# A change to a kernel

A Trainium2 kernel in Tile. Each change is traced through the code before it is run; then its result is given, and at the end why.

## The kernel

This version passes the check below. Parts that the changes do not touch are left out, as marked.

~~~python
from contextlib import ExitStack, nullcontext
import concourse.bass as bass
import concourse.tile as tile
from concourse import mybir
from concourse.masks import make_identity
from concourse._compat import with_exitstack
F32 = mybir.dt.float32
F32R = mybir.dt.float32r
BF16 = mybir.dt.bfloat16
I32 = mybir.dt.int32
U8 = mybir.dt.uint8
AF = mybir.ActivationFunctionType
ALU = mybir.AluOpType
AX = mybir.AxisListType
PSUM = bass.MemoryType.PSUM
P = 128
D = 256
NB = 32
S = 64
GB = 4
NG = NB // GB
NH = 16
NW = 12
NE = 3
BIG = 1.0e30
def f32(ap):
    return ap.bitcast(F32) if ap.dtype == F32R else ap
class View:
    def __init__(self, root, path, ap):
        self.root, self.path, self.ap = root, path, ap
    def _step(self, name, p, k):
        return View(self.root, self.path + ((name, p, k),), getattr(self.ap, name)(*p, **k))
    def __getitem__(self, key):
        return self._step("__getitem__", (key,), {})
    def rearrange(self, *p, **k):
        return self._step("rearrange", p, k)
    def unsqueeze(self, *p):
        return self._step("unsqueeze", p, {})
    def broadcast_to(self, *p):
        return self._step("broadcast_to", p, {})
    def bitcast(self, *p):
        return self._step("bitcast", p, {})
    @property
    def dtype(self):
        return self.ap.dtype
    @property
    def shape(self):
        return self.ap.shape
    def real(self):
        v = self.root.real()
        for name, p, k in self.path:
            v = getattr(v, name)(*p, **k)
        return v
class Root:
    def __init__(self, slot, tiles, ap, psum):
        self.slot, self.tag, self.tiles, self.bufs, self.psum = slot, slot[1], tiles, len(tiles), psum
        self.at = None
        self.view = View(self, (), ap)
    def real(self):
        return self.tiles[self.at]
class Op:
    pass
class Plan:
    RING = {"pj": 40}
    def __init__(self, engines):
        self.engines = engines
        self.ops, self.on, self.due, self.extra = [], False, 0.0, []
        self.scratch = None
        self.n = 0
        self.tiles, self.early, self.turns, self.named = {}, {}, {}, {}
    def tile(self, pool, key, shape, dt, tag, name, bufs, psum=False):
        if psum and not self.on:
            return pool.tile(shape, dt, tag=tag, name=name, bufs=bufs)
        slot = (key, tag)
        tiles = self.tiles.get(slot)
        if tiles is None:
            tiles = self.tiles[slot] = [pool.tile(shape, dt, tag=f"{tag}_{i}", name=f"{tag}_{i}", bufs=1) for i in range(bufs)]
            self.early[slot] = []
        assert tuple(tiles[0].shape) == tuple(shape) and tiles[0].dtype == dt, (slot, shape)
        if not self.on:
            r = Root(slot, tiles, None, psum)
            r.at = self.turns[slot] = (self.turns.get(slot, -1) + 1) % bufs
            self.early[slot] = [x for x in self.early[slot] if x.at != r.at] + [r]
            self.named[tiles[r.at].tensor.name if hasattr(tiles[r.at], "tensor") else tiles[r.at].name] = r
            return r.real()
        if self.scratch is None:
            import concourse.bacc as bacc
            self.scratch = bacc.Bacc("TRN2", target_bir_lowering=False, num_devices=1)
        self.n += 1
        ap = self.scratch.dram_tensor(f"s{self.n}", tuple(shape), dt, kind="ExternalInput").ap()
        return Root(slot, tiles, ap, psum).view
    def give(self, key, tag, tiles):
        self.tiles[key, tag], self.early[key, tag] = tiles, []
    def engine(self, key):
        plan = self
        class Engine:
            def __getattr__(self, method):
                f = getattr(plan.engines[key], method)
                def call(*p, **k):
                    if not plan.on:
                        return f(*p, **k)
                    o = Op()
                    o.key, o.method, o.p, o.k, o.due, o.extra = key, method, p, k, plan.due, plan.extra
                    plan.extra = []
                    plan.ops.append(o)
                return call
        return Engine()
    @staticmethod
    def is_ap(x):
        return isinstance(x, View) or isinstance(x, bass.AP)
    def place(self, x):
        ap = x.ap if isinstance(x, View) else x
        root = x.root if isinstance(x, View) else self.named.get(ap.tensor.name)
        steps = [tuple(s) for s in ap.ap]
        f = steps[0][0] or 1
        n = steps[0][1]
        p0, f0 = ap.offset // f, ap.offset % f
        ext = sum((c - 1) * abs(s) for s, c in steps[1:]) + 1
        return (root or ap.tensor.name, root, p0, p0 + n, f0, f0 + ext)
    def ends(self, o):
        k = dict(o.k)
        p = list(o.p)
        outs = [p[0]] if p and self.is_ap(p[0]) else []
        rest = p[1:]
        for name, x in k.items():
            if name in ("out", "accum_out"):
                outs.append(x)
            elif self.is_ap(x):
                rest.append(x)
        return outs, [x for x in rest if self.is_ap(x)]
    def cost(self, o):
        outs, ins = o.outs, o.ins
        width = lambda x: max(1, self.size(x))
        w = width(outs[0])
        if o.key == "T":
            if o.method == "transpose":
                return 0.11, 0.25, (1, 1)
            l, r = ins[0], ins[1]
            k_, m_ = l.shape[0], self.size(l)
            rows = 4 if k_ <= 32 else 2 if k_ <= 64 else 1
            cols = 4 if m_ <= 32 else 2 if m_ <= 64 else 1
            n_ = self.size(r)
            if l.dtype == F32:
                return max(n_ * 1.67e-3, 0.1 if rows * cols == 1 else 0) / (rows * cols), 0.3, (rows, cols)
            return max(n_ * 0.418e-3, 0.12 if rows * cols == 1 else 0) / (rows * cols), 0.25, (rows, cols)
        if o.key == "S":
            return 0.06, 2.2, None
        w = max([w] + [width(x) for x in ins])
        if o.key == "V":
            if o.method == "reciprocal":
                return 0.16 + w * 6e-3, 0.05, None
            if w <= 16:
                return 0.17, 0.05, None
            fast = o.method in ("tensor_copy", "tensor_scalar") and not any(isinstance(x, View) and x.root.psum for x in ins)
            return 0.14 + w * (0.55e-3 if fast else 1.05e-3), 0.05, None
        if o.key == "A":
            gelu = any(x == AF.Gelu_apprx_tanh for x in o.p)
            exp = any(x == AF.Exp or x == AF.Square for x in o.p)
            return 0.115 + w * 0.92e-3 + (0.1 if any(self.is_ap(x) for n, x in o.k.items() if n in ("bias", "scale")) else 0), 0.1, "gelu" if gelu else "exp" if exp else None
        if o.method == "memset":
            return 0.1 + w * 0.85e-3, 0.05, None
        if w <= 16:
            return 0.5, 0.05, None
        three = len([x for x in ins if width(x) > 1]) > 1
        return 0.08 + w * (2.3e-3 if three and not self.repeats(ins[1]) else 1.95e-3), 0.05, None
    @staticmethod
    def repeats(x):
        ap = x.ap if isinstance(x, View) else x
        return any(s == 0 for s, _ in list(ap.ap)[-1:])
    @staticmethod
    def size(x):
        n = 1
        for c in x.shape[1:]:
            n *= c
        return n
    def go(self):
        self.on = False
        atoms = self.link()
        for a_ in self.order(atoms):
            for o in a_.ops:
                real = lambda x: x.real() if isinstance(x, View) else x
                getattr(self.engines[o.key], o.method)(*[real(x) for x in o.p], **{k: real(x) for k, x in o.k.items()})
        self.ops = []
# ... lines 184 to 217 left out
    def order(self, atoms):
# ... lines 219 to 241 left out
        for at in atoms:
            at.wait = len(at.before)
            at.at = 0.0
            at.urgent = at.due - (3.0 if at.key in "VA" and any(isinstance(x, View) and x.root.psum for o in at.ops for x in o.ins) else 0.0)
# ... lines 246 to 331 left out
def mk_kernel(ctx: ExitStack, tc: tile.TileContext, a: dict, out: bass.AP):
    nc = tc.nc
    plan = Plan(dict(V=nc.vector, A=nc.scalar, G=nc.gpsimd, T=nc.tensor, S=nc.sync))
    V, A, G, T, SY = [plan.engine(k) for k in "VAGTS"]
    last, fixed = {}, [False, None]
    def ordered(i):
        if fixed[0] and i.engine in (nc.vector.engine, nc.scalar.engine, nc.gpsimd.engine, nc.tensor.engine, fixed[1]) and ("DMA" not in type(i).__name__ or i.engine == fixed[1]):
            if i.engine in last:
                tc.add_manual_dep(i, last[i.engine], mybir.DependencyInfo(mybir.DependencyClass.NoSync, mybir.DependencyReason.DATA), reason="order")
            last[i.engine] = i.name
    nc.push_inst_callback(ordered)
    pool = lambda name, bufs=1, **k: ctx.enter_context(tc.tile_pool(name=name, bufs=bufs, **k))
# ... lines 344 to 350 left out
    def nm(s):
        cnt[0] += 1
        return f"{s}_{cnt[0]}"
    def ct(shape, dt, tag):
        return const.tile(shape, dt, tag=tag, name=tag)
    def wt(shape, dt, tag, bufs=2):
        if cur["boot"]:
            if tag == "kfm":
                return boot[:, 1024:1536].rearrange("p (k t) -> p k t", t=P)
            if tag == "z" and "z1" in bootz:
                return boot[:, 0:512].rearrange("p (k t) -> p k t", k=2)
            o = {"xTh": 0, "xTl": 512, "qfm": 1536, "craw": 2048, "z": 2048}.get(tag)
            if o is None:
                return small.tile(shape, dt, tag=tag + "b", name=nm(tag), bufs=1)
            v = (bootx if dt == F32R else boot)[:, o:o + 512]
            return v.rearrange("p (k t) -> p k t", k=2)
        return plan.tile(cur["w"], "w", shape, dt, tag, nm(tag), bufs)
# ... lines 368 to 370 left out
    def lt(shape, dt, tag, bufs=2):
        return cur["l0"].tile(shape, dt, tag=tag, name=nm(tag), bufs=bufs)
    def ps(tag, bufs):
        return plan.tile(pcur["p"], "p", [P, 512], F32, tag, nm(tag), bufs, True)
    def pj():
        if pcur["pj"] == 0:
            return ps("pt", 3)
        return ps("pj", 4)
    def mm(o, l, r, start, stop):
        T.matmul(o, l, r, start=start, stop=stop)
    psl0 = tc.tile_pool(name="psl0", bufs=2, space=PSUM)
# ... lines 382 to 396 left out
    vecs = ct([P, a["vecs"].shape[1]], F32, "vecs")
    def vec(name):
        c, n = vec_cols[name]
        return vecs[:, c:c + n]
    def split(hi, lo, src):
        V.tensor_copy(hi, src)
        V.tensor_tensor(lo, src, f32(hi), ALU.subtract)
    def load_unit(w, key, slot, ap, rows=None, mul=None, biases=(), then=None):
        cur["rawn"] += 1
        if cur["raws"] == 2 or cur["rawn"] % 2:
            raw = plan.tile(wraw, "r", [P, 2, D], F32, "wraw", nm("wraw"), 2)
        else:
            raw = wraws[cur["rawn"] // 2 % (cur["raws"] - 2)]
        SY.dma_start(raw, ap.rearrange("(k p) n -> p k n", p=P))
        yield
        for fn in biases:
            fn(raw)
        t = plan.tile(wpool if slot < NW else cur["w"], "ww", [P, 2, 2, D], F32R, f"w{slot}", nm("w"), 1)
        if rows is not None:
            for k in range(2):
                if mul is None:
                    V.tensor_scalar(raw[:, k], raw[:, k], rows[:, k:k + 1], None, ALU.mult)
                else:
                    V.tensor_scalar(raw[:, k], raw[:, k], rows[:, k:k + 1], mul, ALU.mult, ALU.mult)
        elif mul is not None:
            V.tensor_scalar(raw, raw, mul, None, ALU.mult)
        V.tensor_copy(t[:, 0], raw)
        G.tensor_tensor(t[:, 1], raw, f32(t[:, 0]), ALU.subtract)
        w[key] = (t[:, 0], t[:, 1])
        if then:
            then()
        yield
    def bias_f(dst, bvec, base=None):
        def fn(raw):
            for oc in range(2):
                p_ = pj()
                for k in range(2):
                    mm(p_[:, 0:1], raw[:, k, oc * P:(oc + 1) * P], bvec[:, k:k + 1], k == 0, k == 1)
                if base is not None:
                    V.tensor_tensor(dst[:, oc:oc + 1], p_[:, 0:1], base[:, oc:oc + 1], ALU.add)
                else:
                    V.tensor_copy(dst[:, oc:oc + 1], p_[:, 0:1])
        return fn
    def load_row(base):
        rr = plan.tile(small, "s", [1, D], F32, "rr", nm("rr"), 1)
        SY.dma_start(rr, base.rearrange("(o n) -> o n", o=1))
        return rr
    def bias_row(dst, bvec, base=None):
        def fn(raw):
            p_ = pj()
            for k in range(2):
                bb = plan.tile(small, "s", [P, P], F32, "bb", nm("bb"), 2)
                V.tensor_copy(bb, bvec[:, k:k + 1].broadcast_to([P, P]))
                mm(p_[:, 0:D], bb, raw[:, k, :], k == 0, k == 1 and base is None)
            if base is not None:
                mm(p_[:, 0:D], ones[0:1, :], load_row(base), False, True)
            V.tensor_copy(dst, p_[:, 0:D])
        return fn
    def spread_row(dst, base):
        p_ = pj()
        mm(p_[:, 0:D], ones[0:1, :], load_row(base), True, True)
        V.tensor_copy(dst, p_[:, 0:D])
    x4 = a["x"].rearrange("(g n) c s -> g n c s", n=2)
    c4 = a["ctx"].rearrange("(g n) c s -> g n c s", n=2)
    def l0_load(pr):
        xd = lt([P, 2, D], F32, "xd", 2)
        cd = lt([P, 2, D], F32, "cd", 2)
        xt = lt([P, D], F32, "xt", 2)
        for t, src in ((xd, x4), (cd, c4)):
            for hf in range(2):
                SY.dma_start(t[hf * 64:hf * 64 + 64], src[pr].rearrange("n c s -> c n s"))
            if pr == 0 and t is xd:
                SY.dma_start(vecs, a["vecs"])
        SY.dma_start(xt, x4[pr].rearrange("n c s -> (n c) s"))
        return xd, cd, xt
    l0c = tc.tile_pool(name="l0c", bufs=1)
    l0cpool = l0c.__enter__()
    c0 = lambda shape, dt, tag: l0cpool.tile(shape, dt, tag=tag, name=tag)
    l0p = tc.tile_pool(name="l0", bufs=2)
    cur["l0"] = l0p.__enter__()
    def setup_view(i, o):
        return vbds[i].rearrange("p b h d -> p (b h d)")[0:64, o * 512:(o + 1) * 512]
# ... lines 479 to 482 left out
    GT = c0([P, 2, P], F32, "GT")
    MT = c0([P, 512], F32, "MT")
# ... lines 485 to 494 left out
    def fold_g():
        p_ = pj()
        for hp in range(4):
            for e in range(2):
                h, r, j = 2 * hp + e, hp % 2, hp // 2
                mm(p_[r * 64:r * 64 + 64, j * P + e * 64: j * P + e * 64 + 64], wq0[:, h, :], wk0[:, h, :], True, True)
        A.activation(GT.rearrange("p j m -> p (j m)"), p_[:, 0:256], AF.Copy, scale=0.125)
    def bias0():
        p_ = pj()
        for hp in range(4):
            for e in range(2):
                h = 2 * hp + e
                mm(p_[e * 64:e * 64 + 64, hp:hp + 1], wk0[:, h, :], bq0[:, h:h + 1], True, True)
        A.activation(bT, p_[:, 0:4], AF.Copy, scale=0.125)
    def fold_m():
        p_ = pj()
        for r in range(2):
            for h in range(8):
                mm(p_[r * 64:r * 64 + 64, h * 64:(h + 1) * 64], wv0[:, h, :], wo0[:, h, :], True, True)
        V.tensor_copy(MT, p_)
    def const0():
        p_ = pj()
        for half in range(2):
            for h in range(8):
                mm(p_[half * 64:half * 64 + 64, 0:1], wo0[:, h, :], bv0[:, h:h + 1], h == 0, h == 7)
        V.tensor_tensor(cst0, p_[:, 0:1], vec("L0_bo"), ALU.add)
# ... lines 521 to 528 left out
    bq3 = ct([P, 2], F32, "bq3")
    bk3 = ct([P, 2], F32, "bk3")
    bv3 = ct([P, 2], F32, "bv3")
    bq3c = ct([P, 2], F32, "bq3c")
# ... lines 533 to 536 left out
    def weights1(w):
        return [load_unit(w, "k", 0, a["L1_WkT"], rows=g1, biases=[bias_f(bk1, vec("L1_ln_beta"))]),
                load_unit(w, "v", 1, a["L1_WvT"], rows=g1, biases=[bias_f(bv1, vec("L1_ln_beta"))]),
                load_unit(w, "q", 2, a["L1_WqT"], mul=0.25),
                load_unit(w, "o", 3, a["L1_WoT"], rows=gate, biases=[bias_row(row1, bv1)],
                          then=lambda: V.tensor_scalar(row1, row1, gt, None, ALU.mult))]
    def weights2(w):
        return [load_unit(w, "k", 4, a["L2_wk"]), load_unit(w, "v", 5, a["L2_wv"]),
                load_unit(w, "q", 6, a["L2_q_w"], mul=1.0 / 16, then=lambda: G.tensor_scalar(bq2, vec("L2_q_b"), 1.0 / 16, None, ALU.mult)),
                load_unit(w, "o", 7, a["L2_out_w"], biases=[bias_row(row2, vec("L2_bv"), a["L2_out_b"])])]
    def weights2m(w):
        return [load_unit(w, f"1{j}", 8 + j, a["L2_mlp_w1"][:, j * D:(j + 1) * D], rows=vec("L2_postnorm_w")) for j in range(4)] + \
               [load_unit(w, f"2{j}", (12, 13, 2, 3)[j], a["L2_mlp_w2"][j * D:(j + 1) * D], then=(lambda: spread_row(row2m, a["L2_mlp_b2"])) if j == 0 else None)
                for j in range(4)]
    s1, sb1 = vec("L3_ln1_s"), vec("L3_ln1_b")
    def weights3s(w):
        return [load_unit(w, "k", 0, a["L3_wk"], rows=s1, biases=[bias_f(bk3, sb1, vec("L3_bk"))]),
                load_unit(w, "v", 1, a["L3_wv"], rows=s1, biases=[bias_f(bv3, sb1, vec("L3_bv"))]),
                load_unit(w, "q", 4, a["L3_wq"], rows=s1, mul=0.25, biases=[bias_f(bq3, sb1, vec("L3_bq"))],
                          then=lambda: V.tensor_scalar(bq3, bq3, 0.25, None, ALU.mult)),
                load_unit(w, "o", 6, a["L3_w_ao"], biases=[bias_row(row3a, bv3, a["L3_b_ao"])])]
    def weights3c(w):
        return [load_unit(w, "k", 5, a["L3_wkc"]), load_unit(w, "v", 7, a["L3_wvc"]),
                load_unit(w, "q", 8, a["L3_w_q"], rows=vec("L3_ln2_s"), mul=0.25, biases=[bias_f(bq3c, vec("L3_ln2_b"), vec("L3_b_q"))],
                          then=lambda: V.tensor_scalar(bq3c, bq3c, 0.25, None, ALU.mult)),
                load_unit(w, "o", 9, a["L3_w_co"], biases=[bias_row(row3c, vec("L3_bvc"), a["L3_b_co"])])]
    def weights3m(w):
        return [load_unit(w, f"1{j}", 10 + j, a["L3_w1"][:, j * D:(j + 1) * D], rows=vec("L3_ln3_s"),
                          biases=[bias_f(b13[:, 2 * j:2 * j + 2], vec("L3_ln3_b"), vec("L3_b1")[:, 2 * j:2 * j + 2])]) for j in range(4)] + \
               [load_unit(w, f"2{j}", j, a["L3_w2"][j * D:(j + 1) * D], then=(lambda: spread_row(row3m, a["L3_b2"])) if j == 0 else None)
                for j in range(4)]
    mrows = ct([P, 16, 64], BF16, "mrow")
# ... lines 569 to 574 left out
    def masks():
# ... lines 576 to 590 left out
        for i in range(2):
            SY.dma_start(m3[i * 64:(i + 1) * 64], a["mask3"])
        V.tensor_scalar(c3, m3, -1.0, 10000.0, ALU.add, ALU.mult)
        A.activation(gt, vec("L1_gate"), AF.Tanh)
        V.tensor_copy(gate, gt.broadcast_to([P, 2]))
        fixed[0] = was
    def rsqrt(dst, var, n, eps):
        t = plan.tile(small, "s", [P, n], F32, "rsq", nm("rsq"), 3)
        V.tensor_scalar(t, var, eps, None, ALU.add)
        G.tensor_tensor(dst, t, nhalf[:, 0:n], ALU.pow)
    def pair():
        return pcur["p"].tile([P, 2, 512], F32, tag="sc", name=nm("sc"), bufs=2)
    def l0_stats(pr, loaded=None):
        xd, cd, xt = loaded or l0_load(pr)
        st = lt([P, 2, 6], F32, "st0")
        mv = lt([P, 2, 2], F32, "mv0")
        for n in range(2):
            V.bn_stats(st[:, n], xd[:, n])
            V.bn_aggr(mv[:, n], st[:, n])
        e, E = ("G", G) if pr else ("V", V)
        sq = lt([P, 2], F32, "sq0")
        E.tensor_tensor(sq, mv[:, :, 0], mv[:, :, 0], ALU.mult)
        E.tensor_tensor(mv[:, :, 1], mv[:, :, 1], sq, ALU.add)
        return dict(xd=xd, cd=cd, xt=xt, mv=mv, T=[None] * 4, U=[us[(pr * 2 + n) % 4] for n in range(2)])
    def l0_norm(pr, s):
# ... lines 616 to 621 left out
        var = lt([P, 2], F32, "var0")
# ... lines 623 to 625 left out
        rstd = lt([P, 2], F32, "rstd0")
# ... lines 627 to 632 left out
        for n in range(2):
            E.tensor_scalar(xd[:, n], xd[:, n], sA[:, n:n + 1], sB[:, n:n + 1], ALU.mult, ALU.add)
    def two():
        return ps("pt", 3), ps("pt", 3)
    def l0_queries(s, j):
# ... lines 638 to 649 left out
    def l0_values(s, n):
        p_ = two()
        for kh in range(2):
            r = slice(kh * 64, kh * 64 + 64)
            mm(p_[kh], s["cd"][r, n, kh * P:kh * P + P], MT[r], True, True)
        s["post"] = [lambda: A.copy(s["U"][n][:, 0], p_[0]), lambda: V.tensor_copy(s["U"][n][:, 1], p_[1])]
    def l0_evict(s, i):
        s["post"][i]()
    def l0_scores(s, hp, n):
        p_ = pair()
        for qh in range(2):
            for r in range(2):
                rr = slice(r * 64, r * 64 + 64)
                mm(p_[:, r, qh * D:(qh + 1) * D], s["T"][hp][rr, n, qh * P:(qh + 1) * P], s["cd"][rr, n], True, True)
        return dict(p=p_, e=[], sm=[])
    def l0_max(u):
        u["mx"] = lt([P, 4], F32, "mx0", 4)
        V.tensor_reduce(u["mx"], u["p"].rearrange("p r (q k) -> p (r q) k", q=2), AX.X, ALU.max, negate=True)
    def l0_exp(u, r):
        sm = lt([P, 2], F32, "sm0", 8)
        e = lt([P, 2, D], F32, "E0", 8)
        for qh in range(2):
            i = r * 2 + qh
            A.activation(e[:, qh], u["p"][:, r, qh * D:(qh + 1) * D], AF.Exp, bias=u["mx"][:, i:i + 1], accum_out=sm[:, qh:qh + 1])
        u["e"].append(e)
        u["sm"].append(sm)
    def l0_scale(u, r):
        rs = lt([P, 2], F32, "rs0", 8)
        V.reciprocal(rs, u["sm"][r])
        e = u["e"][r]
        G.tensor_tensor(e, e, rs.unsqueeze(2).broadcast_to([P, 2, D]), ALU.mult)
    def l0_turn(u, r):
        pt = ps("pt", 3)
        for kh in range(2):
            for qh in range(2):
                T.transpose(pt[:, kh * D + qh * P: kh * D + qh * P + P], u["e"][r][:, qh, kh * P:(kh + 1) * P], ident)
        pe = lt([P, 512], F32, "PT0", 6)
        u.setdefault("pt", []).append(pe)
        if r == 0:
            return lambda: V.tensor_copy(pe, pt)
        return lambda: A.copy(pe, pt)
    def l0_out(s, hp, e, us_, x1):
        if hp == 0 and e == 0:
            s["av"] = ps("av", 1)
        av = s["av"]
        h = 2 * hp + e
        for kh in range(2):
            for n in range(2):
                mm(av[n * 64:(n + 1) * 64, 0:D], s["U"][n][:, kh, h * 64:(h + 1) * 64], us_[n]["pt"][e][:, kh * D:(kh + 1) * D],
                    h == 0 and kh == 0, h == 7 and kh == 1)
        if h == 7:
            V.scalar_tensor_tensor(x1, av[:, 0:D], cst0, s["xt"], ALU.add, ALU.add)
    def ln_stats(x, tag):
        st = wt([P, 2, 6], F32, "st" + tag, 2)
        mv = wt([P, 2, 2], F32, "mv" + tag, 2)
        for i in range(2):
            V.bn_stats(st[:, i], x[:, i])
            V.bn_aggr(mv[:, i], st[:, i])
        rstd = wt([P, 2], F32, "rstd" + tag, 2)
        rsqrt(rstd, mv[:, :, 1], 2, 1e-5)
        return mv, rstd
    def ln_apply(x, mv, rstd, tag):
        z = wt([P, 2, D], F32, "z", 2)
        nmr = wt([P, 2], F32, "nmr" + tag, 2)
        V.scalar_tensor_tensor(nmr, mv[:, :, 0], -1.0, rstd, ALU.mult, ALU.mult)
        for i in range(2):
            A.activation(z[:, i], x[:, i], AF.Identity, bias=nmr[:, i:i + 1], scale=rstd[:, i:i + 1])
        return z
    def to_fm(x, tag=""):
        p_ = pj()
        for k in range(2):
            for i in range(2):
                T.transpose(p_[:, k * D + i * P:k * D + (i + 1) * P], x[:, i, k * P:(k + 1) * P], ident)
        hi, lo = fm_tiles(tag)
        hf, lf = hi.rearrange("p k t -> p (k t)"), lo.rearrange("p k t -> p (k t)")
        A.copy(hf, p_)
        V.tensor_tensor(lf, p_, f32(hf), ALU.subtract)
        return (hi, lo)
    def fm_tiles(t=""):
        n = {"": 4, "o": 2, "h": 2, "n": 1}[t]
        hi = wt([P, 2, D], F32R, "xTh" + t, n)
        lo = wt([P, 2, D], F32R, "xTl" + t, n)
        return hi, lo
    def terms(w, x):
        return [(w[0], x[0], k) for k in range(2)] + [(w[0], x[1], k) for k in range(2)] + [(w[1], x[0], k) for k in range(2)]
    def proj_f(w, x, oc, p_):
        tt = terms(w, x)
        for i, (ww, xx, k) in enumerate(tt):
            mm(p_, ww[:, k, oc * P:(oc + 1) * P], xx[:, k, :], i == 0, i == len(tt) - 1)
    def proj_t(w, x, i, p_, first=True, last=True):
        tt = terms(w, x)
        for j, (ww, xx, k) in enumerate(tt):
            mm(p_, xx[:, k, i * P:(i + 1) * P], ww[:, k, :], first and j == 0, last and j == len(tt) - 1)
    def fm_out(w, x, tag, bias=None):
        o = wt([P, 2, D], F32, tag, 2)
        p_ = pj()
        for oc in range(2):
            proj_f(w, x, oc, p_[:, oc * D:(oc + 1) * D])
        for oc in range(2):
            put(o[:, oc], p_[:, oc * D:(oc + 1) * D], bias and bias[:, oc:oc + 1])
        return o
    def put(d, s_, bias):
        if bias is None:
            A.copy(d, s_)
        else:
            A.activation(d, s_, AF.Identity, bias=bias)
    def k_out(w, x, bias):
        o = wt([P, 4, P], F32, "kfm", 2).rearrange("p (i c) t -> p i c t", i=2)
        p_ = pj()
        for oc in range(2):
            proj_f(w, x, oc, p_[:, oc * D:(oc + 1) * D])
        for oc in range(2):
            put(o[:, :, oc], p_[:, oc * D:(oc + 1) * D].rearrange("p (i t) -> p i t", i=2), bias[:, oc:oc + 1])
        return o
    def v_out(w, x, vb, vl, part=None):
        p_ = pj()
        for i in range(2):
            proj_t(w, x, i, p_[:, i * D:(i + 1) * D])
        for b in range(2):
            for e in range(2):
# ... lines 770 to 772 left out
                else:
                    dst = vb[e][part * 64:(part + 1) * 64]
                dst = dst.rearrange("p (i b) h d -> p i b h d", b=2)[:, :, b, :, e * 16:(e + 1) * 16]
                if vl == 1 and b == 0 and e == 0:
                    V.tensor_copy(dst, src)
                else:
                    A.copy(dst, src)
    def kbd_make(kt, kbs_, part=None):
        for h in range(8):
            r = slice(16 * h, 16 * h + 16)
            if part is None:
                SY.dma_start(kbs_[0][r, :, :, :, h % 2, :].rearrange("p i c b k -> p (i c b) k"), kt[r].rearrange("p i c (b k) -> p (i c b) k", k=64))
            else:
                for i in range(2):
                    SY.dma_start(kbs_[i][r, part, :, :, h % 2, :].rearrange("p c b k -> p (c b) k"), kt[r, i].rearrange("p c (b k) -> p (c b) k", k=64))
    def a_scores(u):
        st, i, kb = u["st"], u["i"], u["kb"]
        pr = u["g"] * 2 + i
        s4_ = plan.tile(pcur["p"], "p", [P, 4, 512], F32, "s4", nm("s4"), 1, True)[:, :, 0:256]
        for c in range(2):
            oc, part = (u["s"], c) if u["two"] else (c, 0)
            mrow = st["mrow"][part]
            cols = s4_.rearrange("p r (h c k) -> p r c h k", h=2, c=2) if u["two"] else s4_.rearrange("p r (c h k) -> p r c h k", c=2, h=2)
            tiles = [(r, b) for r in range(4) for b in range(2)]
            for fill in ((True, False) if mrow is not None else (False,)):
                for r, b in tiles:
                    o = cols[b * 64:(b + 1) * 64, r, c]
                    rr = slice(32 * r, 32 * r + 32)
                    if fill:
                        mm(o, ind[32 * r:32 * r + 4, mrow, b * 64:(b + 1) * 64], mrows[32 * r:32 * r + 4, pr].unsqueeze(1).broadcast_to([4, 2, 64]), True, False)
                    else:
                        mm(o, st["q"][rr, oc, (i * 2 + b) * 64:(i * 2 + b + 1) * 64], kb[rr, part if u["two"] else i, oc, b], mrow is None, True)
        u["ng"] = ng = 8 if u["two"] else 16
        u["nk"] = 1024 // ng
        u["src"] = s4_.rearrange("p r (h k) -> p r h k", k=u["nk"])
        u["e"] = wt([P, 4, 256], F32, "E", NE)
        u["ev"] = u["e"].rearrange("p r (h k) -> p r h k", k=u["nk"])
        u["mx"] = wt([P, 16], F32, "mx", 4)[:, 0:ng]
        u["sm"] = wt([P, 16], F32, "sm", 4)[:, 0:ng]
    heads = lambda t: t.rearrange("p (r h) -> p r h", r=4)
    def a_mask_load(u):
        if u["kind"] == "x":
            mk = u["mk"] = wt([P, 64], F32, "mk", 3)
            SY.dma_start(mk, a["mask4"][(u["g"] * 2 + u["i"]) * P:(u["g"] * 2 + u["i"] + 1) * P])
            u["ck"] = wt([P, 64], F32, "ck", 3)
    def a_mask(u):
        if u["kind"] == "x":
            V.tensor_scalar(u["ck"], u["mk"], -1.0, 10000.0, ALU.add, ALU.mult)
        else:
            u["mk"], u["ck"] = m3, c3
        spread = lambda t: t.unsqueeze(1).unsqueeze(1).broadcast_to([P, 4, 4, 64])
        V.tensor_tensor(u["ev"], u["src"], spread(u["mk"]), ALU.mult)
        G.tensor_tensor(u["ev"], u["ev"], spread(u["ck"]), ALU.add)
        u["src"] = u["ev"]
    def a_max(u):
        V.tensor_reduce(heads(u["mx"]), u["src"], AX.X, ALU.max, negate=True)
    def a_sub(u):
        scnt[0] += u["kind"] != "k"
        E = G if u["kind"] != "k" and scnt[0] % 2 == 0 else V
        E.tensor_tensor(u["ev"], u["src"], heads(u["mx"]).unsqueeze(3).broadcast_to([P, 4, u["ng"] // 4, u["nk"]]), ALU.add)
    def a_exp(u):
        A.activation(u["e"], u["e"], AF.Exp)
    def a_sum(u):
        V.tensor_reduce(heads(u["sm"]), u["ev"], AX.X, ALU.add)
        V.reciprocal(u["sm"], u["sm"])
    def a_scale(u):
        if u["kind"] != "k":
            return
        n2 = u["ng"] // 8
        for x in range(2):
            sl = u["ev"][:, :, x * n2:(x + 1) * n2]
            G.tensor_tensor(sl, sl, heads(u["sm"])[:, :, x * n2:(x + 1) * n2].unsqueeze(3).broadcast_to([P, 4, n2, u["nk"]]), ALU.mult)
    def a_rows(u):
        u["rx"] = []
        if u["kind"] != "k":
            for c in range(2):
                rx = wt([P, 8, 16], F32, "rx", 4)
                A.copy(rx.rearrange("p (r h) d -> p r h d", r=4), heads(u["sm"])[:, :, 2 * c:2 * c + 2].unsqueeze(3).broadcast_to([P, 4, 2, 16]))
                u["rx"].append(rx)
    def a_turn(u, c):
        pt = pj()
        for r in range(4):
            T.transpose(pt[:, r * P:(r + 1) * P], u["e"][:, r, c * P:(c + 1) * P], ident)
        pe = wt([P, 4, P], F32, "PTe", 4)
        A.copy(pe.rearrange("p h q -> p (h q)"), pt)
        u.setdefault("pt", []).append(pe)
    def a_values(u):
        st, i = u["st"], u["i"]
        o_ = u["at"] = pj()
        for c, rx in enumerate(u["rx"]):
            T.transpose(o_[:, D + c * P:D + (c + 1) * P], rx.rearrange("p h d -> p (h d)"), ident)
        for oc in ((u["s"],) if u["two"] else (0, 1)):
            pts = u["pt"] if u["two"] else [u["pt"][oc]]
            for b in range(2):
                for j in range(len(pts)):
                    for hp in range(4):
                        mm(o_[hp * 32:(hp + 1) * 32, oc * P + b * 64: oc * P + b * 64 + 64],
                           st["v"][j][:, i * 2 + b, oc * 4 + hp], pts[j][:, hp, b * 64:(b + 1) * 64], j == 0, j == len(pts) - 1)
    def a_fin(u):
        st, i = u["st"], u["i"]
# ... lines 873 to 881 left out
        else:
# ... lines 883 to 886 left out
            G.tensor_tensor(lv, rb, f32(hv), ALU.subtract)
    def out_add(w, x, resid, dst):
        p_ = pj()
        for i in range(2):
            proj_t(w, x, i, p_[:, i * D:(i + 1) * D])
        V.tensor_tensor(dst.rearrange("p i d -> p (i d)"), p_, resid.rearrange("p i d -> p (i d)"), ALU.add)
    def add_row(x, row):
        G.tensor_tensor(x, x, row.unsqueeze(1).broadcast_to([P, 2, D]), ALU.add)
# ... lines 895 to 914 left out
    NS = len(sets)
# ... lines 916 to 928 left out
    steps, when = [], {}
    def step(name, due, fn, *need):
        steps.append(dict(name=name, due=due, fn=fn, need=need))
    def norm_steps(l, g, key, load, due, src=()):
        st = grp.setdefault((l, g), {})
        n = f"{key}{l}{g}"
        def fetch():
            st["raw"] = wt([P, 2, D], F32, "craw", 1)
            SY.dma_start(st["raw"], ctok[g])
# ... lines 938 to 940 left out
        def stats():
            st["ln"] = ln_stats(x(), key)
        def apply():
            st["z"] = ln_apply(x(), *st["ln"], key)
        def turn():
            st[key] = to_fm(st["z"], rg if rg == "n" else "")
# ... lines 947 to 949 left out
        step(n, due, turn, n + "c")
    def turn_steps(l, g, key, due, src=()):
        st = grp.setdefault((l, g), {})
        def turn():
            st[key] = to_fm(xs[g])
        step(f"{key}{l}{g}", due, turn, *src)
    def ctx_steps(l, g, due, src=()):
        st = grp[l, g]
        n = f"c{l}{g}"
        def fetch():
            st["raw"] = wt([P, 2, D], F32, "craw", 1)
            SY.dma_start(st["raw"], a["ctxT"][:, g * D:(g + 1) * D].rearrange("(k p) t -> p k t", p=P))
        def split_():
            hi, lo = fm_tiles()
            A.copy(hi, st["raw"])
            G.tensor_tensor(lo, st["raw"], f32(hi), ALU.subtract)
            st["c"] = (hi, lo)
        step(n + "a", due - 2, fetch, *src)
        step(n, due, split_, n + "a")
    def key_step(l, g, key, w, bias, due, part=None):
        st = grp[l, g]
        n = f"k{l}{g}" + ("" if part is None else str(part))
        def fn():
            kt = k_out(w["k"], st[key], bias)
            kbd_make(kt, kb_of[l, g], part)
        step(n, due, fn, f"{key}{l}{g}")
    def value_step(l, g, key, w, due, part=None, clear=False):
        st = grp[l, g]
        def fn():
            st["v"] = v_of[l, g]
            if clear:
                for t in st["v"]:
                    G.memset(t, 0.0)
            v_out(w["v"], st[key], st["v"] if part is not None else st["v"][0], l, part)
        step(f"v{l}{g}" + ("" if part is None else str(part)), due, fn, f"{key}{l}{g}")
    def query_step(l, g, key, w, bias, row, due):
        st = grp[l, g]
        def fn():
            st["q"] = fm_out(w["q"], st[key], "qfm", bias)
        if row is not None:
            step(f"r{l}{g}", last_of[l, g] + 1, lambda: add_row(xs[g], row), f"q{l}{g}")
        step(f"q{l}{g}", due, fn, f"{key}{l}{g}")
    def out_step(l, g, w):
        def fn():
            out_add(w["o"], grp[l, g]["o"], xs[g], xs[g])
        step(f"o{l}{g}", last_of[l, g] + 3, fn, f"r{l}{g}")
    def mlp_steps(l, g, w, b1, row, key, dues, out_=None):
        st = grp[l, g]
# ... lines 998 to 1011 left out
        def down(j):
            if j == 0:
                plan.extra.append("acc")
                st["acc"] = pj()
            acc = st["acc"]
            for i in range(2):
                proj_t(w[f"2{j}"], st[f"h{j}"], i, acc[:, i * D:(i + 1) * D], j == 0 and i == 0, j == 3 and i == 1)
            if j == 3:
                plan.extra.append("acc")
                V.tensor_tensor(xs[g].rearrange("p i d -> p (i d)"), acc, xs[g].rearrange("p i d -> p (i d)"), ALU.add)
                if out_ is not None:
                    SY.dma_start(out_, xs[g])
# ... lines 1024 to 1029 left out
    for l in range(4):
        for g in range(NG):
# ... lines 1032 to 1039 left out
            elif l == 1:
# ... lines 1041 to 1048 left out
                def post_a(g=g, st=st):
                    st["ao"] = wt([P, 2, D], F32, "z", 2)
                    out_add(w2["o"], st["o"], xs[g], st["ao"])
                    add_row(st["ao"], row2)
                def post_b(g=g, st=st):
                    ss = wt([P, 2], F32, "ss", 2)
                    sqd = wt([P, 2, P], F32, "rb", 2).rearrange("p c t -> p (c t)")
                    for i in range(2):
                        A.activation(sqd, st["ao"][:, i], AF.Square, accum_out=ss[:, i:i + 1])
                    V.tensor_scalar(ss, ss, 1.0 / D, None, ALU.mult)
                    st["rr"] = wt([P, 2], F32, "rrms", 2)
                    rsqrt(st["rr"], ss, 2, 1e-6)
                def post_c(g=g, st=st):
                    for i in range(2):
                        V.tensor_scalar(st["ao"][:, i], st["ao"][:, i], st["rr"][:, i:i + 1], None, ALU.mult)
                def post_d(g=g, st=st):
                    st["n"] = to_fm(st["ao"], "n")
# ... lines 1066 to 1086 left out
    def run(x):
        if x["name"] in when:
            return
        for n_ in x["need"]:
            run(by_name[n_])
        when[x["name"]] = True
        plan.due = x["due"]
        x["fn"]()
# ... lines 1095 to 1121 left out
        st = grp[0, 0]
# ... lines 1123 to 1143 left out
    NP = 4 * 2 * NG
# ... lines 1145 to 1147 left out
        part = None
# ... lines 1149 to 1214 left out
    def load_at(n, gens, every=1):
        for i, gen in enumerate(gens):
            for j in range(2):
                loads.setdefault(n + i * every + j, []).append(gen)
# ... lines 1219 to 1227 left out
    steps.sort(key=lambda x: x["due"])
# ... lines 1229 to 1231 left out
    plan.on = True
# ... lines 1233 to 1241 left out
def kernel(**inputs):
    import numpy as np
    import concourse.bacc as bacc
    from concourse.bass_utils import run_bass_kernel_spmd
    I = {k: np.asarray(v) for k, v in inputs.items()}
    C = np.ascontiguousarray
    heads = lambda w: C(w.reshape(8, 64, 64).transpose(1, 0, 2))
    arr = {
        "x": C(I["x"]), "ctx": C(I["ctx_2048"]), "ctxT": C(I["ctx_2048"].reshape(NB * S, D).T),
        "mask1": C(I["mask_BxS2_bf1"]).view(np.uint8),
        "mask2": C(I["mask_BxS2_ik0"]),
        "mask3": C(I["mask_1x1xSxS2_fc1"].reshape(64, 64)),
        "mask4": C(I["mask_Bx1xSxS2_ff1"].reshape(NB * 64, 64)),
        "L0_Wq": heads(I["L0_xattn_Wq"]), "L0_Wk": heads(I["L0_xattn_Wkv"][:512]), "L0_Wv": heads(I["L0_xattn_Wkv"][512:]),
        "L0_Wo": heads(I["L0_xattn_Wo"].T),
        "L0_bq8": C(I["L0_xattn_bq"].reshape(8, 64).T), "L0_bv8": C(I["L0_xattn_bkv"][512:].reshape(8, 64).T),
        "L1_WqT": C(I["L1_xattn_Wq"].T), "L1_WkT": C(I["L1_xattn_Wk"].T),
        "L1_WvT": C(I["L1_xattn_Wv"].T), "L1_WoT": C(I["L1_xattn_Wo"].T),
        "L2_q_w": C(I["L2_xattn_q_w"]), "L2_wk": C(I["L2_xattn_kv_w"][:, 0::2]), "L2_wv": C(I["L2_xattn_kv_w"][:, 1::2]),
        "L2_out_w": C(I["L2_xattn_out_w"]), "L2_out_b": C(I["L2_xattn_out_b"]),
        "L2_mlp_w1": C(I["L2_xattn_mlp_w1"]), "L2_mlp_w2": C(I["L2_xattn_mlp_w2"]), "L2_mlp_b2": C(I["L2_xattn_mlp_b2"]),
        "L3_wq": C(I["L3_xattn_w_qkv"][:, 0:256]), "L3_wk": C(I["L3_xattn_w_qkv"][:, 256:512]), "L3_wv": C(I["L3_xattn_w_qkv"][:, 512:768]),
        "L3_w_ao": C(I["L3_xattn_w_ao"]), "L3_b_ao": C(I["L3_xattn_b_ao"]),
        "L3_w_q": C(I["L3_xattn_w_q"]), "L3_wkc": C(I["L3_xattn_w_kv"][:, 0:256]), "L3_wvc": C(I["L3_xattn_w_kv"][:, 256:512]),
        "L3_w_co": C(I["L3_xattn_w_co"]), "L3_b_co": C(I["L3_xattn_b_co"]),
        "L3_w1": C(I["L3_xattn_w1"]), "L3_w2": C(I["L3_xattn_w2"]), "L3_b2": C(I["L3_xattn_b2"]),
    }
    cols, vec_cols, c = [], {}, 0
    def addv(name, v):
        nonlocal c
        v = v.reshape(-1, 128).T
        cols.append(v)
        vec_cols[name] = (c, v.shape[1])
        c += v.shape[1]
    dup = lambda v: np.concatenate([v, v])
    addv("L0_gamma", dup(I["L0_xattn_gamma"]))
    addv("L0_beta", dup(I["L0_xattn_beta"]))
    addv("L0_bo", dup(I["L0_xattn_bo"]))
    addv("L1_gate", np.repeat(I["L1_xattn_gate"], 128))
    for n in ("L1_ln_gamma", "L1_ln_beta", "L2_q_b", "L2_postnorm_w", "L2_mlp_b1", "L3_ln1_s", "L3_ln1_b", "L3_ln2_s", "L3_ln2_b",
              "L3_b_q", "L3_ln3_s", "L3_ln3_b", "L3_b1"):
        addv(n, I[n[:2] + "_xattn" + n[2:]])
    addv("L2_bk", I["L2_xattn_kv_b"][0::2])
    addv("L2_bv", I["L2_xattn_kv_b"][1::2])
    for i, n in enumerate(("L3_bq", "L3_bk", "L3_bv")):
        addv(n, I["L3_xattn_b_qkv"][i * 256:(i + 1) * 256])
    for i, n in enumerate(("L3_bkc", "L3_bvc")):
        addv(n, I["L3_xattn_b_kv"][i * 256:(i + 1) * 256])
    arr["vecs"] = C(np.concatenate(cols, axis=1))
    nc = bacc.Bacc("TRN2", target_bir_lowering=False, num_devices=1)
    aps = {k: nc.dram_tensor(f"in_{k}", v.shape, mybir.dt.from_np(v.dtype), kind="ExternalInput").ap() for k, v in arr.items()}
    aps["vec_cols"] = vec_cols
    out = nc.dram_tensor("out_0", (NB, S, D), F32, kind="ExternalOutput").ap()
    with tile.TileContext(nc, schedule_with_timeline_sim=True) as tc:
        mk_kernel(tc, aps, out)
    r = run_bass_kernel_spmd(nc, [{f"in_{k}": v for k, v in arr.items()}], core_ids=[0])
    return r.results[0]["out_0"]
~~~

## The check

Each version is built for the chip and then run in the instruction-level simulator with its race detector on. The run must end, and the outputs must be finite and agree with the reference within bounds. A version can fail by a data race, a semaphore race, a deadlock, NaN or inf, wrong values, a read of memory that it has not written, or a refusal by the build. The simulator fills memory that was never written with NaN and refuses most reads of bytes that still belong to an earlier tile. Tile gives a tile its slot at its first write; tiles of one tag take their slots in the order in which the code first writes them, while other ready work may be reordered; a deadlock over slots is found when the kernel is built.

## Change 1, to the kernel above

~~~diff
--- before.py
+++ after.py
@@ -112,8 +112,10 @@
         ap = x.ap if isinstance(x, View) else x
         root = x.root if isinstance(x, View) else self.named.get(ap.tensor.name)
         steps = [tuple(s) for s in ap.ap]
-        f = steps[0][0] or 1
-        n = steps[0][1]
+        f = 1
+        for c in tuple(ap.tensor.shape)[1:]:
+            f *= c
+        n = (steps[0][1] - 1) * max(1, steps[0][0] // f) + 1
         p0, f0 = ap.offset // f, ap.offset % f
         ext = sum((c - 1) * abs(s) for s, c in steps[1:]) + 1
         return (root or ap.tensor.name, root, p0, p0 + n, f0, f0 + ext)
@@ -144,25 +146,28 @@
                 return max(n_ * 1.67e-3, 0.1 if rows * cols == 1 else 0) / (rows * cols), 0.3, (rows, cols)
             return max(n_ * 0.418e-3, 0.12 if rows * cols == 1 else 0) / (rows * cols), 0.25, (rows, cols)
         if o.key == "S":
-            return 0.06, 2.2, None
+            return 0.64, 2.0, None
         w = max([w] + [width(x) for x in ins])
+        out_of_banks = any(isinstance(x, View) and x.root.psum for x in ins)
         if o.key == "V":
             if o.method == "reciprocal":
-                return 0.16 + w * 6e-3, 0.05, None
+                return 0.14 + w * 7e-3, 0.05, None
             if w <= 16:
-                return 0.17, 0.05, None
-            fast = o.method in ("tensor_copy", "tensor_scalar") and not any(isinstance(x, View) and x.root.psum for x in ins)
-            return 0.14 + w * (0.55e-3 if fast else 1.05e-3), 0.05, None
+                return 0.2, 0.05, None
+            if out_of_banks or o.method in ("tensor_reduce", "bn_stats"):
+                return 0.14 + w * 1.05e-3, 0.05, None
+            return 0.3 + w * (1.05e-3 if o.method in ("tensor_copy", "tensor_scalar") else 1.3e-3), 0.05, None
         if o.key == "A":
             gelu = any(x == AF.Gelu_apprx_tanh for x in o.p)
             exp = any(x == AF.Exp or x == AF.Square for x in o.p)
-            return 0.115 + w * 0.92e-3 + (0.1 if any(self.is_ap(x) for n, x in o.k.items() if n in ("bias", "scale")) else 0), 0.1, "gelu" if gelu else "exp" if exp else None
+            t = 0.115 + w * 0.92e-3 + 0.105 * len([x for n, x in o.k.items() if n in ("bias", "scale") and self.is_ap(x)])
+            return t + (0 if out_of_banks or exp else 0.03), 0.1, "gelu" if gelu else "exp" if exp else None
         if o.method == "memset":
             return 0.1 + w * 0.85e-3, 0.05, None
         if w <= 16:
-            return 0.5, 0.05, None
+            return 0.72 if any(x == ALU.pow for x in o.p) else 0.5, 0.05, None
         three = len([x for x in ins if width(x) > 1]) > 1
-        return 0.08 + w * (2.3e-3 if three and not self.repeats(ins[1]) else 1.95e-3), 0.05, None
+        return 0.1 + w * (2.45e-3 if three and not self.repeats(ins[1]) else 1.95e-3), 0.05, None
     @staticmethod
     def repeats(x):
         ap = x.ap if isinstance(x, View) else x
@@ -414,13 +419,10 @@
         t = plan.tile(wpool if slot < NW else cur["w"], "ww", [P, 2, 2, D], F32R, f"w{slot}", nm("w"), 1)
         if rows is not None:
             for k in range(2):
-                if mul is None:
-                    V.tensor_scalar(raw[:, k], raw[:, k], rows[:, k:k + 1], None, ALU.mult)
-                else:
-                    V.tensor_scalar(raw[:, k], raw[:, k], rows[:, k:k + 1], mul, ALU.mult, ALU.mult)
+                G.tensor_scalar(raw[:, k], raw[:, k], rows[:, k:k + 1], None, ALU.mult)
         elif mul is not None:
-            V.tensor_scalar(raw, raw, mul, None, ALU.mult)
-        V.tensor_copy(t[:, 0], raw)
+            G.tensor_scalar(raw, raw, mul, None, ALU.mult)
+        A.copy(t[:, 0], raw)
         G.tensor_tensor(t[:, 1], raw, f32(t[:, 0]), ALU.subtract)
         w[key] = (t[:, 0], t[:, 1])
         if then:
@@ -549,15 +551,19 @@
                [load_unit(w, f"2{j}", (12, 13, 2, 3)[j], a["L2_mlp_w2"][j * D:(j + 1) * D], then=(lambda: spread_row(row2m, a["L2_mlp_b2"])) if j == 0 else None)
                 for j in range(4)]
     s1, sb1 = vec("L3_ln1_s"), vec("L3_ln1_b")
+    s1q, s2q = ct([P, 2], F32, "s1q"), ct([P, 2], F32, "s2q")
+    def quarter(dst, src):
+        G.tensor_scalar(dst, src, 0.25, None, ALU.mult)
+        return dst
     def weights3s(w):
         return [load_unit(w, "k", 0, a["L3_wk"], rows=s1, biases=[bias_f(bk3, sb1, vec("L3_bk"))]),
                 load_unit(w, "v", 1, a["L3_wv"], rows=s1, biases=[bias_f(bv3, sb1, vec("L3_bv"))]),
-                load_unit(w, "q", 4, a["L3_wq"], rows=s1, mul=0.25, biases=[bias_f(bq3, sb1, vec("L3_bq"))],
+                load_unit(w, "q", 4, a["L3_wq"], rows=quarter(s1q, s1), biases=[bias_f(bq3, sb1, vec("L3_bq"))],
                           then=lambda: V.tensor_scalar(bq3, bq3, 0.25, None, ALU.mult)),
                 load_unit(w, "o", 6, a["L3_w_ao"], biases=[bias_row(row3a, bv3, a["L3_b_ao"])])]
     def weights3c(w):
         return [load_unit(w, "k", 5, a["L3_wkc"]), load_unit(w, "v", 7, a["L3_wvc"]),
-                load_unit(w, "q", 8, a["L3_w_q"], rows=vec("L3_ln2_s"), mul=0.25, biases=[bias_f(bq3c, vec("L3_ln2_b"), vec("L3_b_q"))],
+                load_unit(w, "q", 8, a["L3_w_q"], rows=quarter(s2q, vec("L3_ln2_s")), biases=[bias_f(bq3c, vec("L3_ln2_b"), vec("L3_b_q"))],
                           then=lambda: V.tensor_scalar(bq3c, bq3c, 0.25, None, ALU.mult)),
                 load_unit(w, "o", 9, a["L3_w_co"], biases=[bias_row(row3c, vec("L3_bvc"), a["L3_b_co"])])]
     def weights3m(w):
@@ -596,7 +602,7 @@
         fixed[0] = was
     def rsqrt(dst, var, n, eps):
         t = plan.tile(small, "s", [P, n], F32, "rsq", nm("rsq"), 3)
-        V.tensor_scalar(t, var, eps, None, ALU.add)
+        G.tensor_scalar(t, var, eps, None, ALU.add)
         G.tensor_tensor(dst, t, nhalf[:, 0:n], ALU.pow)
     def pair():
         return pcur["p"].tile([P, 2, 512], F32, tag="sc", name=nm("sc"), bufs=2)
@@ -711,8 +717,8 @@
     def ln_apply(x, mv, rstd, tag):
         z = wt([P, 2, D], F32, "z", 2)
         nmr = wt([P, 2], F32, "nmr" + tag, 2)
-        V.scalar_tensor_tensor(nmr, mv[:, :, 0], -1.0, rstd, ALU.mult, ALU.mult)
         for i in range(2):
+            G.tensor_scalar(nmr[:, i:i + 1], mv[:, i, 0:1], rstd[:, i:i + 1], -1.0, ALU.mult, ALU.mult)
             A.activation(z[:, i], x[:, i], AF.Identity, bias=nmr[:, i:i + 1], scale=rstd[:, i:i + 1])
         return z
     def to_fm(x, tag=""):
@@ -778,13 +784,13 @@
                 else:
                     A.copy(dst, src)
     def kbd_make(kt, kbs_, part=None):
-        for h in range(8):
-            r = slice(16 * h, 16 * h + 16)
+        for e in range(2):
+            src = kt.rearrange("(p e) i c t -> e p i (c t)", e=2)[e]
             if part is None:
-                SY.dma_start(kbs_[0][r, :, :, :, h % 2, :].rearrange("p i c b k -> p (i c b) k"), kt[r].rearrange("p i c (b k) -> p (i c b) k", k=64))
+                SY.dma_start(kbs_[0].rearrange("(p e) h i c b k -> e p h (i c b k)", e=2)[e, :, e], src.rearrange("p i t -> p (i t)"))
             else:
                 for i in range(2):
-                    SY.dma_start(kbs_[i][r, part, :, :, h % 2, :].rearrange("p c b k -> p (c b) k"), kt[r, i].rearrange("p c (b k) -> p (c b) k", k=64))
+                    SY.dma_start(kbs_[i].rearrange("(p e) h i c b k -> e p h i (c b k)", e=2)[e, :, e, part], src[:, i])
     def a_scores(u):
         st, i, kb = u["st"], u["i"], u["kb"]
         pr = u["g"] * 2 + i
@@ -801,7 +807,7 @@
                     if fill:
                         mm(o, ind[32 * r:32 * r + 4, mrow, b * 64:(b + 1) * 64], mrows[32 * r:32 * r + 4, pr].unsqueeze(1).broadcast_to([4, 2, 64]), True, False)
                     else:
-                        mm(o, st["q"][rr, oc, (i * 2 + b) * 64:(i * 2 + b + 1) * 64], kb[rr, part if u["two"] else i, oc, b], mrow is None, True)
+                        mm(o, st["q"][rr, oc, (i * 2 + b) * 64:(i * 2 + b + 1) * 64], kb[rr, :, part if u["two"] else i, oc, b], mrow is None, True)
         u["ng"] = ng = 8 if u["two"] else 16
         u["nk"] = 1024 // ng
         u["src"] = s4_.rearrange("p r (h k) -> p r h k", k=u["nk"])
@@ -817,7 +823,7 @@
             u["ck"] = wt([P, 64], F32, "ck", 3)
     def a_mask(u):
         if u["kind"] == "x":
-            V.tensor_scalar(u["ck"], u["mk"], -1.0, 10000.0, ALU.add, ALU.mult)
+            G.tensor_scalar(u["ck"], u["mk"], -1.0, 10000.0, ALU.add, ALU.mult)
         else:
             u["mk"], u["ck"] = m3, c3
         spread = lambda t: t.unsqueeze(1).unsqueeze(1).broadcast_to([P, 4, 4, 64])
@@ -1055,7 +1061,7 @@
                     sqd = wt([P, 2, P], F32, "rb", 2).rearrange("p c t -> p (c t)")
                     for i in range(2):
                         A.activation(sqd, st["ao"][:, i], AF.Square, accum_out=ss[:, i:i + 1])
-                    V.tensor_scalar(ss, ss, 1.0 / D, None, ALU.mult)
+                    G.tensor_scalar(ss, ss, 1.0 / D, None, ALU.mult)
                     st["rr"] = wt([P, 2], F32, "rrms", 2)
                     rsqrt(st["rr"], ss, 2, 1e-6)
                 def post_c(g=g, st=st):
@@ -1245,6 +1251,7 @@
     from concourse.bass_utils import run_bass_kernel_spmd
     I = {k: np.asarray(v) for k, v in inputs.items()}
     C = np.ascontiguousarray
+    pm = np.arange(D).reshape(8, 2, 16).transpose(0, 2, 1).reshape(-1)
     heads = lambda w: C(w.reshape(8, 64, 64).transpose(1, 0, 2))
     arr = {
         "x": C(I["x"]), "ctx": C(I["ctx_2048"]), "ctxT": C(I["ctx_2048"].reshape(NB * S, D).T),
@@ -1255,14 +1262,14 @@
         "L0_Wq": heads(I["L0_xattn_Wq"]), "L0_Wk": heads(I["L0_xattn_Wkv"][:512]), "L0_Wv": heads(I["L0_xattn_Wkv"][512:]),
         "L0_Wo": heads(I["L0_xattn_Wo"].T),
         "L0_bq8": C(I["L0_xattn_bq"].reshape(8, 64).T), "L0_bv8": C(I["L0_xattn_bkv"][512:].reshape(8, 64).T),
-        "L1_WqT": C(I["L1_xattn_Wq"].T), "L1_WkT": C(I["L1_xattn_Wk"].T),
+        "L1_WqT": C(I["L1_xattn_Wq"].T[:, pm]), "L1_WkT": C(I["L1_xattn_Wk"].T[:, pm]),
         "L1_WvT": C(I["L1_xattn_Wv"].T), "L1_WoT": C(I["L1_xattn_Wo"].T),
-        "L2_q_w": C(I["L2_xattn_q_w"]), "L2_wk": C(I["L2_xattn_kv_w"][:, 0::2]), "L2_wv": C(I["L2_xattn_kv_w"][:, 1::2]),
+        "L2_q_w": C(I["L2_xattn_q_w"][:, pm]), "L2_wk": C(I["L2_xattn_kv_w"][:, 0::2][:, pm]), "L2_wv": C(I["L2_xattn_kv_w"][:, 1::2]),
         "L2_out_w": C(I["L2_xattn_out_w"]), "L2_out_b": C(I["L2_xattn_out_b"]),
         "L2_mlp_w1": C(I["L2_xattn_mlp_w1"]), "L2_mlp_w2": C(I["L2_xattn_mlp_w2"]), "L2_mlp_b2": C(I["L2_xattn_mlp_b2"]),
-        "L3_wq": C(I["L3_xattn_w_qkv"][:, 0:256]), "L3_wk": C(I["L3_xattn_w_qkv"][:, 256:512]), "L3_wv": C(I["L3_xattn_w_qkv"][:, 512:768]),
+        "L3_wq": C(I["L3_xattn_w_qkv"][:, 0:256][:, pm]), "L3_wk": C(I["L3_xattn_w_qkv"][:, 256:512][:, pm]), "L3_wv": C(I["L3_xattn_w_qkv"][:, 512:768]),
         "L3_w_ao": C(I["L3_xattn_w_ao"]), "L3_b_ao": C(I["L3_xattn_b_ao"]),
-        "L3_w_q": C(I["L3_xattn_w_q"]), "L3_wkc": C(I["L3_xattn_w_kv"][:, 0:256]), "L3_wvc": C(I["L3_xattn_w_kv"][:, 256:512]),
+        "L3_w_q": C(I["L3_xattn_w_q"][:, pm]), "L3_wkc": C(I["L3_xattn_w_kv"][:, 0:256][:, pm]), "L3_wvc": C(I["L3_xattn_w_kv"][:, 256:512]),
         "L3_w_co": C(I["L3_xattn_w_co"]), "L3_b_co": C(I["L3_xattn_b_co"]),
         "L3_w1": C(I["L3_xattn_w1"]), "L3_w2": C(I["L3_xattn_w2"]), "L3_b2": C(I["L3_xattn_b2"]),
     }
@@ -1280,13 +1287,16 @@
     addv("L1_gate", np.repeat(I["L1_xattn_gate"], 128))
     for n in ("L1_ln_gamma", "L1_ln_beta", "L2_q_b", "L2_postnorm_w", "L2_mlp_b1", "L3_ln1_s", "L3_ln1_b", "L3_ln2_s", "L3_ln2_b",
               "L3_b_q", "L3_ln3_s", "L3_ln3_b", "L3_b1"):
-        addv(n, I[n[:2] + "_xattn" + n[2:]])
-    addv("L2_bk", I["L2_xattn_kv_b"][0::2])
+        v = I[n[:2] + "_xattn" + n[2:]]
+        addv(n, v[pm] if n in ("L2_q_b", "L3_b_q") else v)
+    addv("L2_bk", I["L2_xattn_kv_b"][0::2][pm])
     addv("L2_bv", I["L2_xattn_kv_b"][1::2])
     for i, n in enumerate(("L3_bq", "L3_bk", "L3_bv")):
-        addv(n, I["L3_xattn_b_qkv"][i * 256:(i + 1) * 256])
+        v = I["L3_xattn_b_qkv"][i * 256:(i + 1) * 256]
+        addv(n, v[pm] if i < 2 else v)
     for i, n in enumerate(("L3_bkc", "L3_bvc")):
-        addv(n, I["L3_xattn_b_kv"][i * 256:(i + 1) * 256])
+        v = I["L3_xattn_b_kv"][i * 256:(i + 1) * 256]
+        addv(n, v[pm] if i == 0 else v)
     arr["vecs"] = C(np.concatenate(cols, axis=1))
     nc = bacc.Bacc("TRN2", target_bir_lowering=False, num_devices=1)
     aps = {k: nc.dram_tensor(f"in_{k}", v.shape, mybir.dt.from_np(v.dtype), kind="ExternalInput").ap() for k, v in arr.items()}
~~~

### Trace

1. The hunks in order.
   - `place`: the row length now comes from `ap.tensor.shape`, and the partition extent counts a stepped partition dim.
   - `cost`: time constants only.
   - `load_unit`: scaling moves from V to G, and the hi copy to `A.copy(t[:, 0], raw)`; tags `wraw`, `w{slot}`.
   - New const tiles `s1q`, `s2q`, [128, 2], filled by `quarter` on G.
   - `rsqrt`, `ln_apply`, `a_mask`, `post_b`: small ops move to G.
   - `kbd_make`: 16-partition DMAs become DMAs by partition parity, on a `p h i c b k` order.
   - `a_scores`: the key operand becomes `kb[rr, :, part..., oc, b]`.
   - Host: `pm` permutes the q and k weight columns and their biases.

2. `place`. For a [128, 2, 2, 2, 2, 64] key tile, f = 2·2·2·2·64 = 1024. A view of every second partition has a first step of 2048, so n = (64−1)·2+1 = 127 starting at p0 = e. The old code would have taken f = 2048 and split the offset wrongly. The new range covers odd and even partitions together, which over-orders rather than under-orders. For a one-dimensional DRAM input the loop leaves f = 1, with no division by zero. `link`, which uses the ranges, is left out. The printed function is sound.

3. `cost`. It returns durations and the same third elements, and touches no memory. `order` is partly left out; the new constants can change the emission order only among atoms whose dependences `link` computes.

4. `load_unit`. Is the G op legal? `raw[:, k]` is [128, 256] F32 in SBUF and `rows[:, k:k + 1]` is [128, 1] in SBUF; the Trainium skill bars GpSimd from PSUM only, and no operand is there. The bias matmuls read `raw` earlier, through `fn(raw)`, before the in-place scale; same code order as before. `A.copy` writes an F32R tile, as `A.copy(hf, p_)` already does, and the subtract then takes the residue of whatever rounding occurred. Closed.

5. Does every caller with both `rows` and `mul` still get its 0.25? The two such callers, `weights3s` "q" and `weights3c` "q", now pass `rows=quarter(...)`. `L1_WqT` and `L2_q_w` pass only `mul`, which takes the `elif`. So the discarded `mul` inside the `rows` branch costs nothing. `s1q` is written in `quarter` before the generator that reads it is even returned. The sources lie in `vecs`, loaded by `SY.dma_start(vecs, a["vecs"])`; Tile or the plan sees the read.

6. Small G ops. `rsqrt` reads `mv[:, :, 1]` or `ss`, both SBUF. In `ln_apply`, `nmr[:, i] = mv[:, i, 0]·rstd[:, i]·(−1)`, the same value as the removed V line, written before the activation that takes it as bias. In `a_mask`, `u["ck"]` = (mk − 1)·10000, written on G and read on G by the later add. In `post_b`, `ss` is scaled in place on G after both `accum_out` writes. No PSUM operand appears in any of them.

7. Host permutation. `np.arange(D).reshape(8, 2, 16).transpose(0, 2, 1)` gives, in each group of 32, index 2·d + e holding old column 16·e + d. First entries: 0, 16, 1, 17; last: 239, 255. So partition parity equals head parity within a row group of 32. Wq, Wk for the attentions of L1, L2 and L3 carry `pm`; so do `L2_q_b`, `L3_b_q`, `L2_bk`, `L3_bq`, `L3_bk`, `L3_bkc`. `bk1`, `bq3` and the other q and k biases from `bias_f` use the permuted weight columns. The v and o weights are untouched. The score's sum over 32 rows is unchanged. Closed.

8. `a_scores` operand. The tile's allocation is left out; the old accesses index six dims, [P, i, c, b, h, k], with extents 2, 2, 2, 2, 64, which also fit the new [P, h, i, c, b, k]. `kb[rr, :, i, oc, b]` is [32, 2, 64] with h step 512 elements, matching the output `o` of [64, 2, 64]. Off-block entries (parity e, h = 1−e) are never written by the new DMAs; who first zeroes them is in left-out code.

9. `kbd_make` with `part is None`. `kt` is [128, 2, 2, 128]; `src` for e = 0 is [64, 2, 256], flattened to [64, 512]. The destination after `"(p e) h i c b k -> e p h (i c b k)"` has dims [2, 64, 2, 512]; `[e, :, e]` gives [64, 512]. Both sides agree: 64 partitions of step 2 in dim 0, 512 contiguous words. The merge is contiguous because h is outside i, c, b, k. Closed for e = 0 and e = 1.

10. `kbd_make` with a part. Is the destination of the same shape as `src[:, i]`? The source is `src[:, i]`, [64, 256], that is c·t = 2·128. The destination uses the same string, so its last axis is the merged (i c b k) of 512. Then `[e, :, e, part]` has four indices on four axes: e picks 1, `:` keeps 64, e picks h, and `part` picks one element out of 512. The result is [64], one float per partition, at element 0 or 1 of the merged row. The removed line kept `c`, `b` and `k`: `kbs_[i][r, part, :, :, h % 2, :]`, 256 elements. For i = 0, part = 0, e = 0: 64 elements against 16384. For i = 1, part = 1, e = 1: the same counts, at offset 1.

11. Can another reading save it, with `part` meaning the i dim? Only if i stood as its own axis; the pattern has it inside the parentheses with c, b and k, so no. The DMA is only recorded while `plan.on`, then issued with real APs in `go` through `getattr(self.engines[o.key], o.method)`. A DMA copy of [64, 256] into [64] has no meaning: sizes differ by 256.

12. Is the branch reached? `key_step(..., part=None)` passes `part` on, and the calls are in left-out lines. The printed consumers are live for two parts: `u["two"]` selects `(u["s"], c)`, `st["mrow"][part]` is indexed per part, `v_out` places values at `part * 64`, and `a_values` loops over two `pt` blocks. The two-part attention therefore needs keys written per part, through this branch.

13. Weighing. Steps 2 to 9 close. Step 10 is certain on any schedule once a two-part layer is traced, and comes while instructions are being built, ahead of any race or numeric question. The remaining doubt is the unseen call with a part. The forecast is a refusal at build time, over the mismatched DMA shapes.

Verdict before the run: the build refuses it (chance of passing: 9 in 100).

### Result

The version passed the check. It also gave the right result on a Trainium2 chip.

## Why change 1 passed

A near version was refused by the build:

~~~text
ValueError: I-4431: Engine Pool is invalid for TensorScalarPtr instruction. Must be DVE. A scalar_tensor_tensor runs only on the Vector engine (DVE), and the compiler refuses the program. Use nc.vector.scalar_tensor_tensor
  line 1208, in mk_kernel: fn()
  line 908, in <lambda>: todo.append((9 + i + j, lambda gen=gen: next(gen)))
  line 425, in load_unit: G.scalar_tensor_tensor(t[:, 1, k], raw[:, k], sc, f32(t[:, 0, k]), ALU.mult, ALU.subtract)
  line 101, in call: return f(*p, **k)
~~~

From that version to this one:

~~~diff
--- before.py
+++ after.py
@@ -113,6 +113,8 @@
         root = x.root if isinstance(x, View) else self.named.get(ap.tensor.name)
         steps = [tuple(s) for s in ap.ap]
-        f = steps[0][0] or 1
-        n = steps[0][1]
+        f = 1
+        for c in tuple(ap.tensor.shape)[1:]:
+            f *= c
+        n = (steps[0][1] - 1) * max(1, steps[0][0] // f) + 1
         p0, f0 = ap.offset // f, ap.offset % f
         ext = sum((c - 1) * abs(s) for s, c in steps[1:]) + 1
@@ -416,12 +418,11 @@
             fn(raw)
         t = plan.tile(wpool if slot < NW else cur["w"], "ww", [P, 2, 2, D], F32R, f"w{slot}", nm("w"), 1)
-        for k in range(2):
-            sc = rows[:, k:k + 1] if rows is not None else mul
-            if sc is None:
-                A.copy(t[:, 0, k], raw[:, k])
-                G.tensor_tensor(t[:, 1, k], raw[:, k], f32(t[:, 0, k]), ALU.subtract)
-            else:
-                A.activation(t[:, 0, k], raw[:, k], AF.Copy, scale=sc)
-                G.scalar_tensor_tensor(t[:, 1, k], raw[:, k], sc, f32(t[:, 0, k]), ALU.mult, ALU.subtract)
+        if rows is not None:
+            for k in range(2):
+                G.tensor_scalar(raw[:, k], raw[:, k], rows[:, k:k + 1], None, ALU.mult)
+        elif mul is not None:
+            G.tensor_scalar(raw, raw, mul, None, ALU.mult)
+        A.copy(t[:, 0], raw)
+        G.tensor_tensor(t[:, 1], raw, f32(t[:, 0]), ALU.subtract)
         w[key] = (t[:, 0], t[:, 1])
         if then:
@@ -717,6 +718,6 @@
         z = wt([P, 2, D], F32, "z", 2)
         nmr = wt([P, 2], F32, "nmr" + tag, 2)
-        G.scalar_tensor_tensor(nmr, mv[:, :, 0], -1.0, rstd, ALU.mult, ALU.mult)
         for i in range(2):
+            G.tensor_scalar(nmr[:, i:i + 1], mv[:, i, 0:1], rstd[:, i:i + 1], -1.0, ALU.mult, ALU.mult)
             A.activation(z[:, i], x[:, i], AF.Identity, bias=nmr[:, i:i + 1], scale=rstd[:, i:i + 1])
         return z
~~~

The easiest place to break was the move of weight preparation and small statistics to Pool, because each moved operation needs a Pool form. The near version fused scale and residue: `G.scalar_tensor_tensor(t[:, 1, k], raw[:, k], sc, f32(t[:, 0, k]), ALU.mult, ALU.subtract)`. The build refused it: "Engine Pool is invalid for TensorScalarPtr instruction. Must be DVE". The deciding rule comes from that message: `scalar_tensor_tensor` runs only on the Vector engine.

This version splits the work. `G.tensor_scalar(raw[:, k], raw[:, k], rows[:, k:k + 1], None, ALU.mult)` scales in place, `A.copy(t[:, 0], raw)` makes the high part, and `G.tensor_tensor(t[:, 1], raw, f32(t[:, 0]), ALU.subtract)` takes the residue of the scaled `raw`. In `ln_apply`, a second `G.scalar_tensor_tensor` becomes a `G.tensor_scalar` per `i`, with pointer `rstd[:, i:i + 1]` and -1.0. The message stopped at `load_unit`, so refusal of the `ln_apply` line alone is not run, though the same rule covers it. The pass shows that the builder takes the pointer-scalar `tensor_scalar` on Pool. All operands are SBUF, as the Trainium skill's ban on GpSimd in PSUM requires.

The trace in hindsight. Steps 10, 11 and 13 went wrong. They held that `[e, :, e, part]` leaves [64] against `src[:, i]` of [64, 256], on an axis read as one merged 512. The part branch does not use the same string as the other branch: its pattern ends in `e p h i (c b k)`, with `i` outside the parentheses. So `part` picks on `i` and leaves [64, 256], with c·b·k = 2·2·64 = 256, which is the shape of `src[:, i]`; step 11's claim that `i` lies inside the parentheses is the same misreading. Step 12's inference that the branch is reached, made without a printed call, is not refuted by the pass; step 13 called the fault certain on the misread pattern. Reading the pattern against the old `kbs_[i][r, part, :, :, h % 2, :]`, which gives the required 256, was the check to repeat before that verdict.

Step 4 closed Pool legality on the PSUM ban alone, and step 6 did the same. The instruction form also decides, as the message shows. The printed `G.tensor_scalar` for `bq2` covered only an immediate scalar; for pointer scalars such as `rows[:, k:k + 1]` and `rstd[:, i:i + 1]` the printed precedent on Pool is `E.tensor_scalar(xd[:, n], xd[:, n], sA[:, n:n + 1], sB[:, n:n + 1], ALU.mult, ALU.add)` in `l0_norm`, where `E` is `G` for every `pr` above 0.

To carry over. When elementwise work moves from Vector to Pool, check the instruction form as well as the memory: `scalar_tensor_tensor` is refused on Pool, while the `tensor_scalar` and `tensor_tensor` split used here builds.
